# A change to a kernel

A Trainium2 kernel in raw Bass. Each change is traced through the code before it is run; then its result is given, and at the end why.

## The inputs

From the reference program:

~~~python
kernel_name = 'mk_cond_resid_d2_seqx_r4_114e7a'
~~~

The reference program's inputs, by name, type and shape:

~~~text
x: float32 [2, 1024, 256]
cond_1024: float32 [2, 256]
mask_Bx1x1xS_ff0: float32 [2, 1, 1, 1024]
L0_cond_Wx: float32 [256, 1024]
L0_cond_Wh: float32 [256, 1024]
L0_cond_b: float32 [1024]
L1_cond_c_attn_w: float32 [256, 768]
L1_cond_c_attn_b: float32 [768]
L1_cond_c_proj_w: float32 [256, 256]
L1_cond_c_proj_b: float32 [256]
L1_cond_uk_w: float32 [256, 256]
L1_cond_uk_b: float32 [256]
L1_cond_uv_w: float32 [256, 256]
L1_cond_uv_b: float32 [256]
~~~

## The kernel

This version passes the check below. Parts that the changes do not touch are left out, as marked.

~~~python
from contextlib import ExitStack
# ... lines 2 to 7 stand in the diff
AX = mybir.AxisListType.X
P = 128
BATCH, SEQ, D = 2, 1024, 256
HEADS, HDIM = 16, 16
KT = D // P
QUADS = 4
LANES = 32
GATES = 4
HALF = GATES * LANES
STEPS = 16
BLOCK = P
PHASES = SEQ // BLOCK
# ... lines 20 to 33 stand in the diff
            return ctx.enter_context(nc.sbuf_tensor(name, shape, dt))
        def bank(name):
# ... lines 36 to 42 stand in the diff
        bx = sb("bx", [P, GATES * D])
        condT = sb("condT", [P, KT, BATCH])
        cond4 = sb("cond4", [P, KT, BATCH, QUADS])
        Wqk = sb("Wqk", [P, TILES, 2, KT, P])
        Bqk = sb("Bqk", [2, TILES, 2, P])
        Wv = sb("Wv", [P, KT, TILES, P])
# ... lines 49 to 57 stand in the diff
        identh = sb("identh", [P, P], BF16)
        sel = sb("sel", [P, P])
        tri = sb("tri", [P, P])
        tri_t = sb("tri_t", [P, P])
# ... lines 62 to 75 stand in the diff
        VIMG = sb("VIMG", [QUADS, BODIES, P])
        wst = sb("wst", [P, 2, KT, P])
        bst = sb("bst", [2, 2, P])
# ... lines 79 to 87 stand in the diff
        junk = sb("junk", [P, QUADS, P])
        PT = sb("PT", [P, QUADS, PHASES, BLOCK])
        PTi = sb("PTi", [QUADS, BLOCK])
        oT = sb("oT", [P, BLOCK])
        rec = sb("rec", [P, BLOCK])
        OT = sb("OT", [P, BLOCK])
        OUT = [sb(f"out_rows{i}", [P, BATCH, D]) for i in range(2)]
        gp = [bank(f"gates_ps{b}") for b in range(KT)]
        S = [bank(f"scores_ps{j}") for j in range(QUADS)]
        PV = bank("pv_ps")
        misc = bank("misc_ps")
        def sems(text):
# ... lines 100 to 110 stand in the diff
        max0_done, max_done, mt_done, pv_ready, oT_ready, OT_ready = sems(
            "max0_done max_done mt_done pv_ready oT_ready OT_ready")
        g_ready, t_done, th_done, c_done, tc_done, h_done = [
            [sem(f"{name}{b}") for b in range(KT)]
            for name in ("g_ready", "t_done", "th_done", "c_done", "tc_done", "h_done")]
# ... lines 116 to 125 stand in the diff
            return BODIES * (ph - 1) + n
        def late_tiles_before(ph, n):
            return BODIES * (ph - 1 - CHUNK) + n
        def wait(eng, semaphore, count):
            if not (isinstance(count, int) and count <= 0):
# ... lines 131 to 146 stand in the diff
            for ph in range(1, PHASES + 1):
                body(ph, 0, int(ph < PHASES), 1, int(ph > 1))
                with eng.Fori(1, BODIES) as n:
                    body(ph, n, int(ph < PHASES), 1, 1)
            body(PHASES + 1, 0, 0, 0, 1)
        @block.sync
        def _(sp):
            for dst, source in LOADS:
                sp.dma_start(dst[:], source).then_inc(loaded, 16)
            sp.dma_start(bx[:, :], b_x.partition_broadcast(P)).then_inc(loaded, 16)
# ... lines 157 to 178 stand in the diff
                    sp.dma_start(x1st[:], X1[cur][:, :, batch, :]).then_inc(x1st_in, 16)
                    if B > 1:
# ... lines 181 to 190 stand in the diff
                                     kst[:, (B - 1) * BLOCK:B * BLOCK]).then_inc(k_stored, 16)
# ... lines 192 to 199 stand in the diff
                    sp.dma_start(vst[:, 0:B, :].rearrange("p k m -> p (k m)"),
# ... lines 201 to 207 stand in the diff
                    for b in range(BATCH):
                        sp.dma_start(out[b, i * BLOCK:(i + 1) * BLOCK, :], OUT[i % 2][:, b, :]).then_inc(out_stored, 16)
# ... lines 210 to 225 stand in the diff
                nc.gpsimd.tensor_copy(vimg_st[:], VIMG[:, n]).then_inc(vimg_ready, 1)
                pool.wait_ge(misc_ready, misc_use(ph, n, new, old, "img2") + 1)
                nc.gpsimd.tensor_copy(kimg_st[:], KIMG[:, (n + 1) % BODIES]).then_inc(kimg_ready, 1)
            bodies(pool, body)
        @block.tensor
        def _(pe):
            mm = nc.tensor.matmul
            def group(b, lhsT, rhs, start, stop):
                for j in range(QUADS):
                    lo = j * D + b * HALF
                    last = mm(gp[b][LANES * j:LANES * j + BATCH, 0:HALF], lhsT, rhs[:, lo:lo + HALF],
                              start=start, stop=stop, skip_group_check=True, tile_position=(0, LANES * j))
                return last
# ... lines 239 to 253 stand in the diff
                o = misc[:, BATCH * tile:BATCH * tile + BATCH]
                for k in range(KT):
# ... lines 256 to 262 stand in the diff
                last = mm(S[b][0:QUADS, :], ones_mask[0:1, 0, 0:QUADS], Buv[:].rearrange("p t m -> p (t m)"), start=False, stop=True)
            last.then_inc(img_mm, 1)
            pe.wait_ge(img_made, 2)
            pe.wait_ge(xp_in[0], 16)
            inject(0)
            def body(ph, n, lstm, new, old):
                t = BLOCK * ph + STEPS * n
                T = tiles_before(ph, n)
                cur, B = (ph - 1) % 2, ph
                Bold = ph if inner(n) else ph - 1
                mask_at = (B - 1) * BLOCK
                def open_misc(name):
# ... lines 275 to 292 stand in the diff
                            last = mm(PV[quad(j), 0:BLOCK], vst[:, kb, quad(j)], PT[:, j, kb, :],
                                      start=False, stop=kb == total - 1, skip_group_check=True,
                                      tile_position=(0, LANES * j))
                    return last
                for st in range(STEPS):
                    if lstm:
                        for k in range(KT):
                            pe.wait_ge(h_done[k], t + st + 1)
                            for b in range(KT):
# ... lines 302 to 390 stand in the diff
                        tile = (n - 1) % TILES if inner(n) else TILES - 1
                        mm(misc[:, 0:D], OT[:, :], Wp[:, tile, :], start=True, stop=True).then_inc(misc_ready, 1)
                    if lstm:
                        nxt = (st + 1) % STEPS
                        if nxt == 0:
                            pe.wait_ge(xp_in[0], 16 * (BODIES * ph + n + 2))
                        if nxt == STEPS // 2:
                            pe.wait_ge(xp_in[1], 16 * (BODIES * ph + n + 1))
# ... lines 399 to 403 left out
        def _(act):
# ... lines 405 to 407 left out
            nc.scalar.activation(kimg[:, :].rearrange("p (b t) -> p t b", b=BATCH),
                                 misc[:, 0:BODIES].rearrange("p (t b) -> p t b", b=BATCH), ACT.Copy).then_inc(img_copied, 1)
            def body(ph, n, lstm, new, old):
                t = BLOCK * ph + STEPS * n
# ... lines 412 to 424 stand in the diff
                        for b in range(KT):
                            act.wait_ge(t_done[b], t + st + 1)
                            nc.scalar.activation(
                                G[b][:, now, :, 0:GATES].rearrange("p r g -> p g r"),
                                Tsb[b][:, :].rearrange("p (g r) -> p g r", g=GATES)[:, :, 0:BATCH],
                                ACT.Tanh).then_inc(th_done[b], 1)
                        for b in range(KT):
# ... lines 432 to 461 stand in the diff
            v = nc.vector
            dve.wait_ge(loaded, N_LOAD)
            for w, of_sigmoids, of_tanh in ((Wx, 0.5, None), (Wh, 0.25, 0.5)):
                gates = w[:].rearrange("p k (m g c) -> p (k m) g c", g=GATES, c=LANES)
# ... lines 466 to 468 left out
            gates = bx[:, :].rearrange("p (m g c) -> p m g c", g=GATES, c=LANES)
            v.tensor_scalar(gates[:, :, 0:3, :], gates[:, :, 0:3, :], 0.5, None, ALU.mult).then_inc(scaled, 1)
            for b in range(KT):
                v.memset(xp_st[b][:, :], 0.0)
                v.memset(gp[b][:, :], 0.0)
                v.memset(G[b][:, :, :, ONES_AT:ONES_AT + 2], 1.0)
# ... lines 475 to 493 stand in the diff
            dve.wait_ge(img_mm, 2)
            for b in range(BATCH):
                last = v.tensor_tensor(VIMG[:, b * TILES:(b + 1) * TILES, :],
                                       S[b][0:QUADS, :].rearrange("p (t m) -> p t m", t=TILES),
                                       headr[:, :].unsqueeze(1).to_broadcast([QUADS, TILES, P]), ALU.mult)
            last.then_inc(img_made, 1)
# ... lines 500 to 505 stand in the diff
                    if full > 0:
                        last = v.reduce_max(mx[:, j, 2 + c // CHUNK:3 + c // CHUNK], S[j][:, 0:full * BLOCK], AX)
                    if full < CHUNK:
                        last = v.tensor_tensor_reduce(out=junk[:, j, :], in0=S[j][:, full * BLOCK:(full + 1) * BLOCK],
                                                      in1=tri[:, :], scale=1.0, scalar=NEG, op0=ALU.add, op1=ALU.max,
                                                      accum_out=mx[:, j, 1:2])
                    return last
                for st in range(STEPS):
                    now, nxt = st % 2, (st + 1) % 2
                    if lstm:
# ... lines 516 to 518 left out
                        for b in range(KT):
                            dve.wait_ge(th_done[b], t + st + 1)
                            for r in range(BATCH):
                                last = v.tensor_tensor_reduce(
                                    out=products[b][:, r, :].rearrange("p (a k) -> p a k", a=2),
                                    in0=G[b][:, now, r, :].rearrange("p (a k) -> p a k", a=2)[:, :, 0:2],
                                    in1=G[b][:, now, r, GATES - 1:C_AT + 1:C_AT - GATES + 1].unsqueeze(1).to_broadcast([P, 2, 2]),
                                    scale=0.5, scalar=0.0, op0=ALU.mult, op1=ALU.add,
                                    accum_out=G[b][:, nxt, r, C_AT:C_AT + 1])
                            last.then_inc(c_done[b], 1)
                        for b in range(KT):
# ... lines 530 to 552 stand in the diff
                        where = STEPS * n + half * STEPS // 2
                        for k in range(KT):
                            dve.wait_ge(h_done[k], at + STEPS // 2 + 1)
                        for b in range(BATCH):
                            last = v.scalar_tensor_tensor(
                                X1[ph % 2][:, :, b, bass.ds(where, STEPS // 2)],
# ... lines 559 to 582 stand in the diff
                        o = OUT[cur][:, (n - 1) // TILES, :] if inner(n) else OUT[1 - cur][:, BATCH - 1, :]
                        dve.wait_ge(misc_ready, misc_use(ph, n, new, old, "proj") + 1)
                        v.tensor_tensor(o, o, misc[:, 0:D], ALU.add).then_inc(misc_free, 1)
            bodies(dve, body)
def _positions():
    import numpy as np
    feature = np.array([[64 * (q // 32) + 32 * k + q % 32 for q in range(128)] for k in range(2)])
    column = np.array([256 * g + 64 * j + 32 * b + p for j in range(4) for b in range(2) for g in range(4) for p in range(32)])
    return feature, column
def kernel(**inputs):
    import numpy as np
# ... lines 594 to 596 left out
    g = {k: np.asarray(v) for k, v in inputs.items()}
# ... lines 598 to 604 left out
        for at, value in ones:
# ... lines 606 to 613 left out
    rows = in_slots(np.ascontiguousarray(g["L1_cond_c_proj_w"].T)).transpose(2, 1, 0)
    block = np.arange(P) // LANES
    arrays = {
# ... lines 617 to 620 left out
        "h0": by_feature(g["cond_1024"].T),
        "w_qk": w_qk.transpose(0, 3, 1, 2, 4),
        "b_qk": b_qk,
        "w_v": in_slots(by_feature(c_w[:, 2 * D:])),
        "b_v": in_slots(c_b[2 * D:], [(HDIM, 1.0)])[None],
        "w_p": rows[:, :, feature.reshape(-1)],
        "b_p": g["L1_cond_c_proj_b"][feature.reshape(-1)],
        "w_uk": in_slots(by_feature(g["L1_cond_uk_w"].T)),
        "b_uk": in_slots(g["L1_cond_uk_b"], [(MAX_ROW, 1.0)])[None],
        "w_uv": in_slots(by_feature(g["L1_cond_uv_w"].T)),
# ... lines 631 to 636 stand in the diff
        "head_col": (block[:, None] == np.arange(QUADS)).astype(np.float32),
        "head_row": (np.arange(QUADS)[:, None] == block).astype(np.float32),
    }
    arrays = {k: np.ascontiguousarray(v) for k, v in arrays.items()}
    nc = _bacc.Bacc("TRN2", target_bir_lowering=False, num_devices=1)
    args = {k: nc.dram_tensor(k, v.shape, _mybir.dt.float32, kind="ExternalInput").ap() for k, v in arrays.items()}
    out = nc.dram_tensor("out", (BATCH, SEQ, D), _mybir.dt.float32, kind="ExternalOutput").ap()
# ... lines 644 to 646 left out
    return rows.reshape(BATCH, SEQ, KT, QUADS, LANES).transpose(0, 1, 3, 2, 4).reshape(BATCH, SEQ, D)
~~~

## The check

Each version is built for the chip and then run in the instruction-level simulator with its race detector on. The run must end, and the outputs must be finite and agree with the reference within bounds. A version can fail by a data race, a semaphore race, a deadlock, NaN or inf, wrong values, a read of memory that it has not written, or a refusal by the build. The simulator fills memory that was never written with NaN and refuses most reads of bytes that still belong to an earlier tile.

## Change 1, to the kernel above

~~~diff
--- before.py
+++ after.py
@@ -2,6 +2,7 @@
 import concourse.bass as bass
 from concourse import mybir
 F32 = mybir.dt.float32
+F32R = mybir.dt.float32r
 BF16 = mybir.dt.bfloat16
 ALU = mybir.AluOpType
 ACT = mybir.ActivationFunctionType
@@ -20,14 +21,17 @@
 BODIES = BLOCK // STEPS
 TILES = HEADS // QUADS
 ROWS = STEPS // 2 * BATCH
+PARTS = 3
 CHUNK = 4
 XCH = P // BATCH
+PIECE = 256
+PIECES = GATES * D // PIECE
 MASK_ROW, MAX_ROW = HDIM, HDIM + 1
 NEG = -1e30
 ONES_AT, C_AT = GATES, 7
 SCALE = HDIM ** -0.5
 def lstm_attention(nc, x_t, wx, wh, b_x, h0, w_qk, b_qk, w_v, b_v, w_p, b_p, w_uk, b_uk, w_uv, b_uv,
-                   mask, ident_in, sel_in, tri_in, tri_t_in, head_col, head_row, out):
+                   mask, ident_in, pick_in, sel_in, tri_in, tri_t_in, head_col, head_row, out):
     ctx = ExitStack()
     with ctx:
         def sb(name, shape, dt=F32):
@@ -36,7 +40,8 @@
             return ctx.enter_context(nc.psum_tensor(name, [P, 512], F32))
         def sem(name):
             return ctx.enter_context(nc.semaphore(name))
-        xp_dram = nc.dram_tensor("gate_inputs", (SEQ * BATCH, GATES * D), F32, kind="Internal").ap()
+        xp_dram = nc.dram_tensor("gate_inputs", (SEQ * BATCH // ROWS, PARTS, ROWS, GATES * D), BF16,
+                                 kind="Internal").ap()
         xT = sb("xT", [P, KT, SEQ, BATCH])
         Wx = sb("Wx", [P, KT, GATES * D])
         Wh = sb("Wh", [P, KT, GATES * D])
@@ -49,9 +54,7 @@
         Bv = sb("Bv", [1, TILES, P])
         Wp = sb("Wp", [P, TILES, D])
         bp = sb("bp", [P, D])
-        Wuk = sb("Wuk", [P, KT, TILES, P])
         Buk = sb("Buk", [1, TILES, P])
-        Wuv = sb("Wuv", [P, KT, TILES, P])
         Buv = sb("Buv", [1, TILES, P])
         ones_mask = sb("ones_mask", [2, BATCH, SEQ])
         ident = sb("ident", [P, P])
@@ -62,14 +65,19 @@
         tri_th = sb("tri_th", [P, P], BF16)
         headc = sb("headc", [P, QUADS])
         headr = sb("headr", [QUADS, P])
-        xp_st = [sb(f"xp_st{i}", [P, GATES * D]) for i in range(2)]
+        xp_st = [sb(f"xp_st{i}", [P, GATES * D], BF16) for i in range(2)]
+        pick = sb("pick_rows", [P, ROWS], BF16)
+        pickf = sb("pick_rows_f32", [P, ROWS])
+        zero = sb("zero", [P, 1])
+        x_st = sb("x_st", [P, KT, XCH * BATCH])
         Tsb = [sb(f"gates_t{b}", [P, HALF]) for b in range(KT)]
         G = [sb(f"gates{b}", [P, 2, BATCH, 8]) for b in range(KT)]
         products = [sb(f"products{b}", [P, BATCH, 4]) for b in range(KT)]
         TC = [sb(f"tanh_c{b}", [P, BATCH]) for b in range(KT)]
         ring = sb("h2_ring", [P, STEPS, KT, BATCH])
         X1 = [sb(f"x1_{i}", [P, KT, BATCH, BLOCK]) for i in range(2)]
-        xps = sb("xps", [P, 2, 512])
+        xps = sb("xps", [P, GATES * D])
+        xp_parts = sb("xp_parts", [P, PARTS, GATES * D], BF16)
         kv_all = sb("kv_all", [P, BODIES, SEQ + PHASES * P])
         KIMG = sb("KIMG", [P, BODIES, QUADS])
         kimg = sb("kimg", [P, BODIES])
@@ -79,9 +87,13 @@
         x1st = sb("x1st", [P, KT, BLOCK])
         kst = sb("kst", [P, SEQ])
         vst = sb("vst", [P, PHASES, P])
+        Wuk = kst[:, :].rearrange("p (k t m) -> p k t m", k=KT, t=TILES)
+        Wuv = vst[:, :, :].rearrange("p (k t) m -> p k t m", k=KT)
         kimg_st = sb("kimg_st", [P, QUADS])
         vimg_st = sb("vimg_st", [QUADS, P])
         qT = sb("qT", [P, BLOCK])
+        q_r = sb("q_rounded", [P, BLOCK], F32R)
+        k_r = sb("k_rounded", [P, SEQ], F32R)
         qaug = sb("qaug", [P, BLOCK])
         mx = sb("mx", [P, QUADS, 4])
         MT = sb("MT", [P, P])
@@ -100,11 +112,11 @@
             return [sem(name) for name in text.split()]
         loaded, ones_set, scaled, ready = sems("loaded ones_set weights_scaled prologue_done")
         xp_mm, xp_add, img_mm, img_copied, img_made = sems("xp_mm xp_add img_mm img_copied img_made")
-        xp_out = [sem(f"xp_out{i}") for i in range(2)]
+        xp_split, xp_out, x_in = sems("xp_split xp_out x_in")
         xp_in = [sem(f"gate_inputs_in{i}") for i in range(2)]
         x1_evac, wst_in, x1st_in, kst_in, vst_in, k_stored, out_stored = sems(
             "x1_evac wst_in x1st_in kst_in vst_in k_stored out_stored")
-        bst_ready, kimg_ready, vimg_ready, vimg_used = sems("bst_ready kimg_ready vimg_ready vimg_used")
+        k_rounded, bst_ready, kimg_ready, vimg_ready, vimg_used = sems("k_rounded bst_ready kimg_ready vimg_ready vimg_used")
         misc_ready, misc_free = sems("misc_ready misc_free")
         p1_ready, p2_ready, exp_done = [[sem(f"{name}_{c}") for c in range(2)]
                                         for name in ("scores_ready", "scores_t_ready", "exp_done")]
@@ -116,10 +128,9 @@
         block = ctx.enter_context(nc.Block())
         LOADS = [(xT, x_t), (Wx, wx), (Wh, wh), (condT, h0), (Wqk, w_qk), (Bqk, b_qk), (Wv, w_v),
                  (Bv, b_v), (Wp, w_p), (Wuk, w_uk), (Buk, b_uk), (Wuv, w_uv), (Buv, b_uv),
-                 (ident, ident_in), (sel, sel_in), (tri, tri_in), (tri_t, tri_t_in),
+                 (ident, ident_in), (pickf, pick_in), (sel, sel_in), (tri, tri_in), (tri_t, tri_t_in),
                  (headc, head_col), (headr, head_row)]
         N_LOAD = 16 * (len(LOADS) + 3)
-        XPN = 2 * SEQ // XCH
         def inner(n):
             return 0 if isinstance(n, int) else 1
         def tiles_before(ph, n):
@@ -131,16 +142,18 @@
                 eng.wait_ge(semaphore, count)
         def misc_use(ph, n, new, old, name):
             first = not inner(n)
-            names = (["q", "k", "img1", "v"] + ["init"] * first + ["max"]) * new + ["sel"] * old + ["img2"] * new + ["proj"] * old
-            before = 8 * tiles_before(ph, n) + (ph - 1) + inner(n) - 2 * (not (ph == 1 and first))
+            names = ["xp"] * (ph < PHASES) + (["q", "k", "img1", "v"] + ["init"] * first + ["max"]) * new + ["sel"] * old + ["img2"] * new + ["proj"] * old
+            before = BODIES * ph + n if ph < PHASES else BODIES * PHASES
+            if ph > 0:
+                before = before + 8 * tiles_before(ph, n) + (ph - 1) + inner(n) - 2 * (not (ph == 1 and first))
             return before + names.index(name)
+        def wait_scores_read(eng, ph, n, j):
+            if (ph if inner(n) else ph - 1) > CHUNK:
+                eng.wait_ge(exp_done[1], QUADS * (late_tiles_before(ph, n) - 1) + j + 1)
+            else:
+                wait(eng, exp_done[0], QUADS * (tiles_before(ph, n) - 1) + j + 1)
         def chunks(blocks):
             return [(c, min(CHUNK, blocks - c)) for c in range(0, blocks, CHUNK)]
-        def wait_exps(eng, ph, n):
-            if (ph if inner(n) else ph - 1) > CHUNK:
-                eng.wait_ge(exp_done[1], late_tiles_before(ph, n))
-            else:
-                wait(eng, exp_done[0], tiles_before(ph, n))
         def bodies(eng, body):
             with eng.Fori(0, BODIES) as n:
                 body(0, n, 1, 0, 0)
@@ -157,22 +170,34 @@
             sp.dma_start(bp[:, :], b_p.partition_broadcast(P)).then_inc(loaded, 16)
             sp.wait_ge(ones_set, 1)
             sp.dma_start(ones_mask[1:2, :, :], mask).then_inc(loaded, 16)
-            for c in range(XPN):
-                sp.wait_ge(xp_add, c + 1)
-                sp.dma_start(xp_dram[c // 2 * P:(c // 2 + 1) * P, c % 2 * 512:(c % 2 + 1) * 512],
-                             xps[:, c % 2, :]).then_inc(xp_out[c % 2], 16)
-            for half in range(2):
-                sp.wait_ge(xp_out[half], 16 * (XPN // 2))
+            def store_gate_inputs(chunk, cols, pieces):
+                sp.wait_ge(xp_split, 4 * pieces)
+                for i in range(PARTS):
+                    sp.dma_start(xp_dram[bass.ds(chunk * (P // ROWS), P // ROWS), i, :, bass.ds(cols, PIECE)],
+                                 xp_parts[:, i, bass.ds(cols, PIECE)]).then_inc(xp_out, 16)
+            def stage_gate_inputs(half, group):
+                sp.dma_start(xp_st[half][0:PARTS * ROWS, :], xp_dram[group].rearrange("s r c -> (s r) c")).then_inc(xp_in[half], 16)
+            def stage_x(chunk):
+                sp.dma_start(x_st[:, :, :], xT[:, :, bass.ds(chunk * XCH, XCH), :].rearrange("p k t b -> p k (t b)")
+                             ).then_inc(x_in, 16)
+            for c in range(PIECES):
+                store_gate_inputs(0, c * PIECE, c + 1)
+            sp.wait_ge(xp_out, 16 * PARTS * PIECES)
             sp.wait_ge(ready, 1)
             for half in range(2):
-                sp.dma_start(xp_st[half][0:ROWS, :], xp_dram[half * ROWS:(half + 1) * ROWS, :]).then_inc(xp_in[half], 16)
+                stage_gate_inputs(half, half)
+            stage_x(1)
             sp.wait_ge(loaded, N_LOAD)
             sp.dma_start(wst[:], Wqk[:, 0]).then_inc(wst_in, 16)
             def body(ph, n, lstm, new, old):
                 t = BLOCK * ph + STEPS * n
                 T = tiles_before(ph, n)
                 cur, B = (ph - 1) % 2, ph
-                row = sp.snap((t + STEPS) % SEQ * BATCH) if lstm else None
+                if lstm:
+                    group = sp.snap((2 * (BODIES * ph + n) + 2) % (2 * PHASES * BODIES))
+                    chunk = sp.snap((2 * ph + 1 + n // PIECES) % (SEQ // XCH))
+                    cols = sp.snap(n % PIECES * PIECE)
+                    x_chunk = sp.snap((2 * ph + 1 + (n + 1) // PIECES) % (SEQ // XCH))
                 batch, next_tile = (sp.snap(n // TILES), sp.snap((n + 1) % TILES)) if inner(n) else (0, 1)
                 if new:
                     sp.wait_ge(x1_evac, 2 * BODIES * ph)
@@ -181,10 +206,15 @@
                         if not inner(n):
                             sp.wait_ge(k_stored, 16 * T)
                         if (B if inner(n) else B - 1) > CHUNK:
-                            sp.wait_ge(p2_ready[1], late_tiles_before(ph, n))
+                            sp.wait_ge(p2_ready[1], QUADS * late_tiles_before(ph, n))
                         else:
-                            sp.wait_ge(p2_ready[0], T)
+                            sp.wait_ge(p2_ready[0], QUADS * T)
                         sp.dma_start(kst[:, 0:(B - 1) * BLOCK], kv_all[:, n, 0:(B - 1) * BLOCK]).then_inc(kst_in, 16)
+                if lstm:
+                    store_gate_inputs(chunk, cols, BODIES * ph + n + PIECES + 1)
+                    sp.wait_ge(misc_ready, misc_use(ph, n, new, old, "xp") + 1)
+                    stage_x(x_chunk)
+                if new:
                     if B < PHASES:
                         sp.wait_ge(misc_free, misc_use(ph, n, new, old, "k") + 1)
                         sp.dma_start(kv_all[:, n, (B - 1) * BLOCK:B * BLOCK],
@@ -192,8 +222,9 @@
                     sp.wait_ge(misc_ready, misc_use(ph, n, new, old, "k") + 1)
                     sp.dma_start(wst[:], Wqk[:, next_tile]).then_inc(wst_in, 16)
                 if lstm:
+                    sp.wait_ge(xp_out, 16 * PARTS * (BODIES * ph + n + PIECES + 1))
                     sp.wait_ge(g_ready[1], t + STEPS // 2)
-                    sp.dma_start(xp_st[0][0:ROWS, :], xp_dram[bass.ds(row, ROWS), :]).then_inc(xp_in[0], 16)
+                    stage_gate_inputs(0, group)
                 if new:
                     sp.wait_ge(misc_free, misc_use(ph, n, new, old, "v") + 1)
                     wait(sp, pv_ready, T)
@@ -201,7 +232,7 @@
                                  kv_all[:, n, SEQ:SEQ + B * P]).then_inc(vst_in, 16)
                 if lstm:
                     sp.wait_ge(g_ready[1], t + STEPS)
-                    sp.dma_start(xp_st[1][0:ROWS, :], xp_dram[bass.ds(row + ROWS, ROWS), :]).then_inc(xp_in[1], 16)
+                    stage_gate_inputs(1, group + 1)
                 if old and not inner(n):
                     i = ph - 2
                     sp.wait_ge(misc_free, misc_use(ph, n, new, old, "proj") + 1)
@@ -210,16 +241,44 @@
             bodies(sp, body)
             sp.wait_ge(out_stored, 16 * BATCH * PHASES)
             sp.wait_ge(wst_in, 16 * (BODIES * PHASES + 1))
+            sp.wait_ge(xp_out, 16 * PARTS * (BODIES * PHASES + PIECES))
         @block.gpsimd
         def _(pool):
+            nc.gpsimd.memset(zero[:, :], 0.0)
             nc.gpsimd.memset(ones_mask[:], 1.0).then_inc(ones_set, 1)
+            pool.wait_ge(ones_set, 1)
+            def split(cols, pieces):
+                x, parts = xps[:, bass.ds(cols, PIECE)], [xp_parts[:, i, bass.ds(cols, PIECE)] for i in range(PARTS)]
+                wait(pool, xp_out, 16 * PARTS * (pieces - PIECES))
+                done = 4 * (pieces - 1)
+                zeros = zero[:, :].to_broadcast([P, PIECE])
+                tt = nc.gpsimd.tensor_tensor
+                tt(parts[0], x, zeros, ALU.add).then_inc(xp_split, 1)
+                pool.wait_ge(xp_split, done + 1)
+                tt(x, x, parts[0], ALU.subtract).then_inc(xp_split, 1)
+                pool.wait_ge(xp_split, done + 2)
+                tt(parts[1], x, zeros, ALU.add).then_inc(xp_split, 1)
+                pool.wait_ge(xp_split, done + 3)
+                tt(parts[2], x, parts[1], ALU.subtract).then_inc(xp_split, 1)
+            for c in range(PIECES):
+                pool.wait_ge(xp_add, c + 1)
+                split(c * PIECE, c + 1)
             pool.wait_ge(loaded, N_LOAD)
             pool.wait_ge(img_made, 2)
             nc.gpsimd.tensor_copy(bst[:], Bqk[:, 0]).then_inc(bst_ready, 1)
             nc.gpsimd.tensor_copy(kimg_st[:], KIMG[:, 0]).then_inc(kimg_ready, 1)
             def body(ph, n, lstm, new, old):
+                cols = pool.snap(n % PIECES * PIECE) if lstm else None
+                if lstm:
+                    pool.wait_ge(misc_free, misc_use(ph, n, new, 0, "xp") + 1)
+                    split(cols, BODIES * ph + n + PIECES + 1)
                 if not new:
                     return
+                if ph > 1:
+                    pool.wait_ge(kst_in, 16 * (tiles_before(ph, n) - BODIES + 1))
+                    old_keys = (ph - 1) * BLOCK
+                    nc.gpsimd.tensor_tensor(k_r[:, 0:old_keys], kst[:, 0:old_keys],
+                                            zero[:, :].to_broadcast([P, old_keys]), ALU.add).then_inc(k_rounded, 1)
                 pool.wait_ge(misc_ready, misc_use(ph, n, new, old, "k") + 1)
                 nc.gpsimd.tensor_copy(bst[:], Bqk[:, (n + 1) % TILES]).then_inc(bst_ready, 1)
                 wait(pool, vimg_used, tiles_before(ph, n))
@@ -239,15 +298,12 @@
             def inject(step):
                 half, k = divmod(step, STEPS // 2)
                 for b in range(KT):
-                    group(b, ident[:, BATCH * k:BATCH * k + BATCH], xp_st[half], True, False)
+                    group(b, pick[:, BATCH * k:BATCH * k + BATCH], xp_st[half], True, False)
             pe.wait_ge(scaled, 1)
-            for c in range(XPN):
-                if c >= QUADS:
-                    pe.wait_ge(xp_add, c - QUADS + 1)
+            for c in range(PIECES):
                 for k in range(KT):
-                    last = mm(S[c % QUADS][:, :],
-                              xT[:, k, c // 2 * XCH:(c // 2 + 1) * XCH, :].rearrange("p t b -> p (t b)"),
-                              Wx[:, k, c % 2 * 512:(c % 2 + 1) * 512], start=k == 0, stop=k == KT - 1)
+                    last = mm(S[c][:, 0:PIECE], xT[:, k, 0:XCH, :].rearrange("p t b -> p (t b)"),
+                              Wx[:, k, c * PIECE:(c + 1) * PIECE], start=k == 0, stop=k == KT - 1)
                 last.then_inc(xp_mm, 1)
             pe.wait_ge(ready, 1)
             for tile in range(TILES):
@@ -256,7 +312,7 @@
                     mm(o, Wuk[:, k, tile, :], condT[:, k, :], start=k == 0, stop=False, skip_group_check=True)
                 last = mm(o, Buk[:, tile, :], ones_mask[0:1, 0, 0:BATCH], start=False, stop=True, skip_group_check=True)
             last.then_inc(img_mm, 1)
-            pe.wait_ge(xp_add, XPN)
+            pe.wait_ge(xp_add, PIECES)
             for b in range(BATCH):
                 for k in range(KT):
                     mm(S[b][0:QUADS, :], cond4[:, k, b, :], Wuv[:, k].rearrange("p t m -> p (t m)"), start=k == 0, stop=False)
@@ -275,18 +331,14 @@
                     wait(pe, misc_free, misc_use(ph, n, new, old, name))
                 def quad(j):
                     return slice(LANES * j, LANES * (j + 1))
-                def scores_t(c, blocks, total):
-                    for kb in blocks:
-                        col = (kb - c) * BLOCK
-                        for j in range(QUADS):
-                            last = mm(S[j][:, col:col + BLOCK], kst[quad(j), kb * BLOCK:(kb + 1) * BLOCK],
-                                      qaug[quad(j), :], start=True, stop=kb != total - 1,
-                                      skip_group_check=True, tile_position=(LANES * j, 0))
+                def scores_t(c, j, total):
+                    for kb in range(c, min(c + CHUNK, total)):
+                        o = S[j][:, (kb - c) * BLOCK:(kb - c + 1) * BLOCK]
+                        last = mm(o, kst[quad(j), kb * BLOCK:(kb + 1) * BLOCK], qaug[quad(j), :], start=True,
+                                  stop=kb != total - 1, skip_group_check=True, tile_position=(LANES * j, 0))
                         if kb == total - 1:
-                            for j in range(QUADS):
-                                last = mm(S[j][:, col:col + BLOCK], identh[:, :], tri_th[:, :], start=False,
-                                          stop=True, skip_group_check=True)
-                    return last
+                            last = mm(o, identh[:, :], tri_th[:, :], start=False, stop=True, skip_group_check=True)
+                    last.then_inc(p2_ready[c // CHUNK], 1)
                 def values(blocks, total):
                     for kb in blocks:
                         for j in range(QUADS):
@@ -302,89 +354,93 @@
                                 last = group(b, ring[:, (st - 1) % STEPS, k, :], Wh[:, k], False, k == KT - 1)
                                 if k == KT - 1:
                                     last.then_inc(g_ready[b], 1)
-                    if st == 0 and old and Bold > CHUNK + 2:
-                        scores_t(CHUNK, range(CHUNK + 2, Bold), Bold).then_inc(p2_ready[1], 1)
-                    if st in (1, 2) and new:
-                        open_misc("q" if st == 1 else "k")
-                        if st == 1:
+                    if st in (0, 1) and old and Bold > CHUNK:
+                        pe.wait_ge(exp_done[0], QUADS * (T - 1) + 2 + st + 1)
+                        scores_t(CHUNK, 2 + st, Bold)
+                    if st in (0, 1) and lstm:
+                        if st == 0:
+                            open_misc("xp")
+                            pe.wait_ge(x_in, 16 * (BODIES * ph + n + 1))
+                        last = mm(misc[:, 0:PIECE], x_st[:, st, :], Wx[:, st, bass.ds(n % PIECES * PIECE, PIECE)],
+                                  start=st == 0, stop=st == KT - 1)
+                        if st == KT - 1:
+                            last.then_inc(misc_ready, 1)
+                    if st in (2, 3) and new:
+                        which = st - 2
+                        open_misc("k" if which else "q")
+                        if not which:
                             pe.wait_ge(wst_in, 16 * (T + 1))
                             pe.wait_ge(bst_ready, T + 1)
                             pe.wait_ge(x1_evac, 2 * BODIES * ph)
                         for k in range(KT):
-                            mm(misc[:, 0:BLOCK], wst[:, st - 1, k, :], X1[cur][:, k, n // TILES, :], start=k == 0, stop=False)
-                        mm(misc[:, 0:BLOCK], bst[:, st - 1, :], ones_mask[:, n // TILES, mask_at:mask_at + BLOCK],
+                            mm(misc[:, 0:BLOCK], wst[:, which, k, :], X1[cur][:, k, n // TILES, :], start=k == 0, stop=False)
+                        mm(misc[:, 0:BLOCK], bst[:, which, :], ones_mask[:, n // TILES, mask_at:mask_at + BLOCK],
                            start=False, stop=True).then_inc(misc_ready, 1)
-                    if st == 3 and new:
+                    if st == 4 and new:
                         open_misc("img1")
                         pe.wait_ge(kimg_ready, T + 1)
                         mm(misc[:, 0:QUADS], qT[:, :], kimg_st[:, :], start=True, stop=True).then_inc(misc_ready, 1)
                         if B > 1:
-                            pe.wait_ge(kst_in, 16 * (T - BODIES + 1))
-                        wait_exps(pe, ph, n)
-                    if new and (st == 3 or (st == 7 and B > CHUNK)):
-                        half = int(st == 7)
+                            pe.wait_ge(k_rounded, T - BODIES + 1)
+                    if new and (st == 4 or (st == 6 and B > CHUNK)):
+                        half = int(st == 6)
                         c, nb = chunks(B)[half]
                         if half:
                             pe.wait_ge(max0_done, late_tiles_before(ph, n) + 1)
                         for j in range(QUADS):
-                            last = mm(S[j][:, 0:nb * BLOCK], qT[quad(j), :], kst[quad(j), c * BLOCK:(c + nb) * BLOCK],
+                            if not half:
+                                wait_scores_read(pe, ph, n, j)
+                            last = mm(S[j][:, 0:nb * BLOCK], q_r[quad(j), :], k_r[quad(j), c * BLOCK:(c + nb) * BLOCK],
                                       start=True, stop=True, tile_position=(LANES * j, 0))
                         last.then_inc(p1_ready[half], 1)
-                    if st == 4 and new:
+                    if st == 5 and new:
                         open_misc("v")
                         pe.wait_ge(x1st_in, 16 * (T + 1))
                         for k in range(KT):
                             mm(misc[:, 0:P], x1st[:, k, :], Wv[:, k, n % TILES, :], start=k == 0, stop=False)
                         mm(misc[:, 0:P], ones_mask[0:1, 0, 0:BLOCK], Bv[:, n % TILES, :], start=False,
                            stop=True).then_inc(misc_ready, 1)
-                    if st == 5 and new and not inner(n):
+                    if st == 6 and new and not inner(n):
                         open_misc("init")
                         for b in range(BATCH):
                             for k in range(KT):
                                 lo = b * D + k * P
                                 last = nc.tensor.transpose(misc[:, lo:lo + P], X1[cur][:, k, b, :], ident[:, :])
                         last.then_inc(misc_ready, 1)
-                    if old and st in (5, 6, 8, 9):
-                        lo = {5: 0, 6: 2, 8: 4, 9: 6}[st]
-                        some = range(lo, min(lo + 2, Bold))
-                        if st == 5:
+                    if old and st in (7, 8, 9):
+                        lo, hi = {7: (0, 2), 8: (2, 5), 9: (5, 8)}[st]
+                        some = range(lo, min(hi, Bold))
+                        if st == 7:
                             pe.wait_ge(vimg_ready, T)
                             mm(PV[:, 0:BLOCK], vimg_st[:, :], PTi[:, :], start=True, stop=False,
                                skip_group_check=True).then_inc(vimg_used, 1)
-                            pe.wait_ge(exp_done[0], T)
+                            pe.wait_ge(exp_done[0], QUADS * T)
                             pe.wait_ge(vst_in, 16 * T)
-                        if st == 8 and some:
-                            pe.wait_ge(exp_done[1], late_tiles_before(ph, n))
+                        if st == 8 and Bold > CHUNK:
+                            pe.wait_ge(exp_done[1], QUADS * late_tiles_before(ph, n))
                         if some:
                             last = values(some, Bold)
                             if some[-1] == Bold - 1:
                                 last.then_inc(pv_ready, 1)
-                    if st == 11 and new:
+                    if st == 9 and new:
                         open_misc("max")
                         pe.wait_ge(mt_done, T + 1)
                         nc.tensor.transpose(misc[:, 0:P], MT[:, :], ident[:, :]).then_inc(misc_ready, 1)
-                    if st == 12 and old:
+                    if new and st in (10, 11, 12, 13):
+                        if st == 10:
+                            pe.wait_ge(misc_free, misc_use(ph, n, new, old, "max") + 1)
+                        scores_t(0, st - 10, B)
+                    if st == 10 and old:
                         open_misc("sel")
                         pe.wait_ge(oT_ready, T)
                         mm(misc[:, 0:BLOCK], sel[:, :], oT[:, :], start=True, stop=True).then_inc(misc_ready, 1)
-                    if new and st in (12, 13):
-                        if st == 12:
-                            pe.wait_ge(misc_free, misc_use(ph, n, new, old, "max") + 1)
-                        nb = min(CHUNK, B)
-                        some = range(0, min(2, nb)) if st == 12 else range(2, nb)
-                        if some:
-                            last = scores_t(0, some, B)
-                            if some[-1] == nb - 1:
-                                last.then_inc(p2_ready[0], 1)
                     if st == 14 and new:
                         open_misc("img2")
                         mm(misc[0:QUADS, 0:BLOCK], kimg_st[:, :], qaug[:, :], start=True,
                            stop=True).then_inc(misc_ready, 1)
-                    if new and st == 15 and B > CHUNK:
-                        pe.wait_ge(exp_done[0], T + 1)
-                        last = scores_t(CHUNK, range(CHUNK, min(CHUNK + 2, B)), B)
-                        if B <= CHUNK + 2:
-                            last.then_inc(p2_ready[1], 1)
+                    if new and st in (14, 15) and B > CHUNK:
+                        pe.wait_ge(exp_done[0], QUADS * T + st - 14 + 1)
+                        scores_t(CHUNK, st - 14, B)
                     if st == 15 and old:
                         open_misc("proj")
                         pe.wait_ge(OT_ready, T)
@@ -412,13 +468,11 @@
                 T = tiles_before(ph, n)
                 B = ph
                 Bold = ph if inner(n) else ph - 1
-                def exps(c, total, heads):
+                def exp(c, j, total, count):
                     nb = min(CHUNK, total - c)
-                    for j in heads:
-                        last = nc.scalar.activation(PT[:, j, c:c + nb, :].rearrange("p k q -> p (k q)"),
-                                                    S[j][:, 0:nb * BLOCK], ACT.Exp)
-                    if heads[-1] == QUADS - 1:
-                        last.then_inc(exp_done[c // CHUNK], 1)
+                    act.wait_ge(p2_ready[c // CHUNK], count)
+                    nc.scalar.activation(PT[:, j, c:c + nb, :].rearrange("p k q -> p (k q)"),
+                                         S[j][:, 0:nb * BLOCK], ACT.Exp).then_inc(exp_done[c // CHUNK], 1)
                 for st in range(STEPS):
                     now, nxt = st % 2, (st + 1) % 2
                     if lstm:
@@ -432,30 +486,30 @@
                             act.wait_ge(c_done[b], t + st + 1)
                             nc.scalar.activation(TC[b][:, :], G[b][:, nxt, :, C_AT], ACT.Tanh).then_inc(tc_done[b], 1)
                     if st in (0, 1) and old and Bold > CHUNK:
-                        if st == 0:
-                            act.wait_ge(p2_ready[1], late_tiles_before(ph, n))
-                        exps(CHUNK, Bold, (0, 1) if st == 0 else (2, 3))
-                    if st == 1 and new:
+                        exp(CHUNK, 2 + st, Bold, QUADS * (late_tiles_before(ph, n) - 1) + 2 + st + 1)
+                    if st == 2 and new:
                         act.wait_ge(misc_ready, misc_use(ph, n, new, old, "q") + 1)
+                        nc.scalar.activation(q_r[:, :], misc[:, 0:BLOCK], ACT.Copy, scale=SCALE)
                         nc.scalar.activation(qT[:, :], misc[:, 0:BLOCK], ACT.Copy, scale=SCALE).then_inc(misc_free, 1)
-                    if st == 2 and new:
+                    if st == 3 and new:
                         act.wait_ge(misc_ready, misc_use(ph, n, new, old, "k") + 1)
                         wait(act, k_stored, 16 * T if B < PHASES else 16 * BODIES * (PHASES - 1))
+                        nc.scalar.activation(k_r[:, (B - 1) * BLOCK:B * BLOCK], misc[:, 0:BLOCK], ACT.Copy)
                         nc.scalar.activation(kst[:, (B - 1) * BLOCK:B * BLOCK], misc[:, 0:BLOCK],
                                              ACT.Copy).then_inc(misc_free, 1)
-                    if st == 4 and new:
+                    if st == 5 and new:
                         act.wait_ge(misc_ready, misc_use(ph, n, new, old, "v") + 1)
                         nc.scalar.activation(kv_all[:, n, SEQ + (B - 1) * P:SEQ + B * P], misc[:, 0:P], ACT.Copy).then_inc(misc_free, 1)
                     if st == 9 and old:
                         act.wait_ge(pv_ready, T)
                         nc.scalar.activation(oT[:, :], PV[:, 0:BLOCK], ACT.Copy).then_inc(oT_ready, 1)
-                    if st in (13, 14) and new:
-                        if st == 13:
-                            act.wait_ge(p2_ready[0], T + 1)
-                        exps(0, B, (0, 1) if st == 13 else (2, 3))
+                    if st in (10, 11, 12, 13) and new:
+                        exp(0, st - 10, B, QUADS * T + st - 10 + 1)
                     if st == 14 and new:
                         act.wait_ge(misc_ready, misc_use(ph, n, new, old, "img2") + 1)
                         nc.scalar.activation(PTi[:, :], misc[0:QUADS, 0:BLOCK], ACT.Exp).then_inc(misc_free, 1)
+                    if st in (14, 15) and new and B > CHUNK:
+                        exp(CHUNK, st - 14, B, QUADS * late_tiles_before(ph, n) + st - 14 + 1)
             bodies(act, body)
         @block.vector
         def _(dve):
@@ -475,19 +529,17 @@
                 v.memset(G[b][:, 0, :, C_AT:C_AT + 1], 0.0)
             v.memset(MT[:, :], 0.0)
             v.tensor_copy(identh[:, :], ident[:, :])
-            v.tensor_copy(tri_th[:, :], tri_t[:, :])
+            v.tensor_copy(pick[:, :], pickf[:, :])
             for r in range(QUADS):
                 v.tensor_copy(cond4[:, :, :, r], condT[:, :, :])
             for k in range(KT):
                 v.tensor_scalar(ring[:, STEPS - 1, k, :], condT[:, k, :], 2.0, None, ALU.mult).then_inc(h_done[k], 1)
             v.memset(products[0][:, :, :], 0.0).then_inc(ready, 1)
             dve.wait_ge(scaled, 1)
-            for c in range(XPN):
+            for c in range(PIECES):
                 dve.wait_ge(xp_mm, c + 1)
-                if c >= 2:
-                    dve.wait_ge(xp_out[c % 2], 16 * (c // 2))
-                v.tensor_tensor(xps[:, c % 2, :], S[c % QUADS][:, :], bx[:, c % 2 * 512:(c % 2 + 1) * 512],
-                                ALU.add).then_inc(xp_add, 1)
+                cols = slice(c * PIECE, (c + 1) * PIECE)
+                v.tensor_tensor(xps[:, cols], S[c][:, 0:PIECE], bx[:, cols], ALU.add).then_inc(xp_add, 1)
             dve.wait_ge(img_copied, 1)
             v.tensor_tensor(KIMG[:, :, :], kimg[:, :].unsqueeze(2).to_broadcast([P, BODIES, QUADS]),
                             headc[:, :].unsqueeze(1).to_broadcast([P, BODIES, QUADS]), ALU.mult).then_inc(img_made, 1)
@@ -500,6 +552,7 @@
             def body(ph, n, lstm, new, old):
                 t = BLOCK * ph + STEPS * n
                 T = tiles_before(ph, n)
+                cols = dve.snap(n % PIECES * PIECE) if lstm else None
                 cur, B = (ph - 1) % 2, ph
                 def maxima(c, j):
                     full = min(CHUNK, B - 1 - c)
@@ -530,23 +583,36 @@
                             dve.wait_ge(tc_done[b], t + st + 1)
                             v.scalar_tensor_tensor(ring[:, st, b, :], G[b][:, now, :, 2], 1.0, TC[b][:, :],
                                                    ALU.add, ALU.mult).then_inc(h_done[b], 1)
-                    if st == 3 and new:
+                    if st == 1 and lstm:
+                        dve.wait_ge(misc_ready, misc_use(ph, n, new, old, "xp") + 1)
+                        dve.wait_ge(xp_split, 4 * (BODIES * ph + n + 1))
+                        v.tensor_tensor(xps[:, bass.ds(cols, PIECE)], misc[:, 0:PIECE], bx[:, bass.ds(cols, PIECE)],
+                                        ALU.add).then_inc(misc_free, 1)
+                    if st == 4 and new:
                         dve.wait_ge(p1_ready[0], T + 1)
                         dve.wait_ge(misc_ready, misc_use(ph, n, new, old, "img1") + 1)
                         v.tensor_copy(mx[:, :, 0], misc[:, 0:QUADS]).then_inc(misc_free, 1)
-                    if st in (3, 4, 5, 6) and new:
-                        last = maxima(0, st - 3)
-                        if st == 6 and B > CHUNK:
+                    if st in (4, 5) and new:
+                        for j in (0, 1) if st == 4 else (2, 3):
+                            last = maxima(0, j)
+                        if st == 5 and B > CHUNK:
                             last.then_inc(max0_done, 1)
-                        elif st == 6:
+                        elif st == 5:
                             last.then_inc(max_done, 1)
-                    if st == 5 and new and not inner(n):
+                    if st in (6, 7) and new and B > CHUNK:
+                        if st == 6:
+                            dve.wait_ge(p1_ready[1], late_tiles_before(ph, n) + 1)
+                            if B == CHUNK + 1:
+                                v.tensor_copy(mx[:, :, 3], mx[:, :, 0])
+                        for j in (0, 1) if st == 6 else (2, 3):
+                            last = maxima(CHUNK, j)
+                        if st == 7:
+                            last.then_inc(max_done, 1)
+                    if st == 6 and new and not inner(n):
                         dve.wait_ge(misc_ready, misc_use(ph, n, new, old, "init") + 1)
                         wait(dve, out_stored, 16 * BATCH * (ph - 2))
                         v.tensor_tensor(OUT[cur][:, :, :], misc[:, :].rearrange("p (b f) -> p b f", b=BATCH),
                                         bp[:, :].unsqueeze(1).to_broadcast([P, BATCH, D]), ALU.add).then_inc(misc_free, 1)
-                    if st == 7 and new and B > CHUNK:
-                        dve.wait_ge(p1_ready[1], late_tiles_before(ph, n) + 1)
                     if lstm and st in (7, 15):
                         half = int(st == 15)
                         at = t + half * STEPS // 2
@@ -559,24 +625,20 @@
                                 ring[:, half * STEPS // 2:(half + 1) * STEPS // 2, :, b].rearrange("p t k -> p k t"), 0.5,
                                 xT[:, :, bass.ds(at, STEPS // 2), b], ALU.mult, ALU.add)
                         last.then_inc(x1_evac, 1)
-                    if st in (7, 8, 9, 10) and new and B > CHUNK:
-                        last = maxima(CHUNK, st - 7)
-                        if st == 10:
-                            last.then_inc(max_done, 1)
-                    if st == 10 and new:
+                    if st == 8 and new:
                         dve.wait_ge(max_done, T + 1)
                         parts = 2 + (B > 1) + (B > CHUNK + 1)
                         v.tensor_reduce(MT[:, MAX_ROW::LANES], mx[:, :, 0:parts], AX, ALU.max,
                                         negate=True).then_inc(mt_done, 1)
-                    if st == 11 and new:
+                    if st == 9 and new:
                         dve.wait_ge(misc_ready, misc_use(ph, n, new, old, "max") + 1)
                         v.tensor_tensor(qaug[:, :], qT[:, :], misc[:, 0:BLOCK], ALU.add).then_inc(misc_free, 1)
-                    if st == 12 and old:
+                    if st == 10 and old:
                         dve.wait_ge(misc_ready, misc_use(ph, n, new, old, "sel") + 1)
                         v.reciprocal(rec[:, 0:BLOCK // 2], misc[:, 0:BLOCK // 2])
-                    if st == 13 and old:
+                    if st == 11 and old:
                         v.reciprocal(rec[:, BLOCK // 2:], misc[:, BLOCK // 2:BLOCK]).then_inc(misc_free, 1)
-                    if st == 14 and old:
+                    if st == 12 and old:
                         dve.wait_ge(misc_free, misc_use(ph, n, new, old, "sel") + 1)
                         v.tensor_tensor(OT[:, :], oT[:, :], rec[:, :], ALU.mult).then_inc(OT_ready, 1)
                     if st == 15 and old:
@@ -631,6 +693,7 @@
         "b_uv": in_slots(g["L1_cond_uv_b"], [(HDIM, 1.0)])[None],
         "mask": g["mask_Bx1x1xS_ff0"].reshape(1, BATCH, SEQ),
         "ident_in": np.eye(P, dtype=np.float32),
+        "pick_in": ((np.arange(P)[:, None] % ROWS == np.arange(ROWS)) & (np.arange(P)[:, None] < PARTS * ROWS)).astype(np.float32),
         "sel_in": ((np.arange(P)[:, None] % LANES == HDIM) & (block[:, None] == block)).astype(np.float32),
         "tri_in": np.where(np.arange(P)[None] > np.arange(P)[:, None], np.float32(NEG), np.float32(0)),
         "tri_t_in": np.where(np.arange(P)[:, None] > np.arange(P)[None], np.float32(NEG), np.float32(0)),
~~~

### Trace

1. Hunks in order.
- Constants: F32R, PARTS=3, PIECE=256, PIECES=1024/256=4. The signature gains `pick_in`.
- `xp_dram` becomes bf16 groups of [3, 16, 1024].
- `Wuk` and `Wuv` become views of `kst` and `vst`. `xp_st` becomes bf16.
- New buffers are `pick`, `pickf`, `zero`, `x_st`, full-width `xps`, `xp_parts`, `q_r` and `k_r`.
- Semaphores: `xp_split`, one `xp_out`, `x_in`, `k_rounded`. LOADS gains `pickf`. `misc_use` gains "xp". `wait_scores_read` replaces `wait_exps`.
- SP: piecewise stores, staging of groups and of `x_st`.
- Pool: three-way split, rounding of old keys into `k_r`.
- PE: `pick` injection, one input projection per body, per-head `scores_t`, steps moved.
- ACT: per-head `exp`, writes of `q_r` and `k_r`.
- DVE: the prologue copy into `tri_th` is replaced by a copy into `pick`; "xp" add; maxima moved.
- Host: `pick_in` array.

2. Space. Removed: `Wuk` and `Wuv` 2*4096 = 8192 bytes, `xp_st` 2*2048 = 4096, in all 12288. Added: `xp_parts` 6144, `pick` 32, `pickf` 64, `zero` 4, `x_st` 1024, `q_r` 512, `k_r` 4096, in all 11876. `xps` stays at 4096. Net is -412 bytes per partition, so the fit is no worse than before.

3. Aliases. Does anything overwrite `Wuk` in `kst` before PE has read it? The first `kst` write is ACT in phase 1, step 3, after `misc_ready` for "k", which PE raises after its prologue matmuls. SP's `kst` load needs B > 1. `vst` is first loaded after `misc_free` of "v". `Wuk` is 2*4*128 = 1024 floats, exactly `kst`; `Wuv` is the same over `vst`. The aliases hold.

4. Count of misc uses. Body ph=0, n=5: before = 5. Body ph=1, n=0: 16+0+0+0 = 16, with "xp" at 16 and "q" at 17. Body ph=1, n=1: 17 + 8 + 0 + 1 - 2 = 24. Body (1,0) uses xp, q, k, img1, v, init, max, img2 = 8 uses, so 16+8 = 24. It matches. At ph=8 the xp part is 128. PE opens them at steps 0, 2, 3, 4, 5, 6, 9, 10, 14, 15, the order of `names`.

5. Split pieces. Let u = 16*ph+n. DVE rewrites `xps` piece u%4 after `xp_split` >= 4*(u+1), which is the end of the split of ordinal u, the last use of those columns. Pool then splits with pieces = u+5 and waits for `xp_out` >= 48*(u+1). Could several stores in flight meet that count by mixture? For u=0, twelve DMAs raise `xp_out`. Pool also waits for `misc_free` of "xp", behind DVE, behind PE's `pe.wait_ge(x_in, 16 * (BODIES * ph + n + 1))`, and `stage_x(1)` was issued after `sp.wait_ge(xp_out, 16 * PARTS * PIECES)`. So all 192 have arrived. For later u, `x_in` number u+1 was issued in body u-1, after body u-2 had waited for 48*(u+3). The full counts stand behind it.

6. `x_st` reuse: SP waits for `misc_ready` of this body's "xp" before `stage_x`, so both matmuls have read it. The next chunk index for n=3 is 2ph+1+(4//4) = 2ph+2, right. Staging groups 2u+2 and 2u+3 follow `xp_out` >= 48*(u+5). Chunk 1, groups 8 to 15, is first needed at u=3, which waits for 8 pieces: four of chunk 0 and four of chunk 1. Exact.

7. Rounded keys. Pool writes `k_r` old columns after the tile's `kst_in`; SP issued that load after `p2_ready` of the previous tile, which PE raises behind the previous reads of `k_r`. ACT writes column block B-1, disjoint from Pool's, after `misc_ready` "k" of this tile. PE reads after `k_rounded`, and through `open_misc("img1")` it has waited on `misc_free` of "k". In phase 1 only ACT's block is read. Pool touches SBUF only. `q_r` and `k_r` are both F32R, and their row tiles go to different banks S[j].

8. Score banks. `wait_scores_read` for the late case asks 4*(late-1)+j+1 of `exp_done[1]`, the previous tile's head j. Within a tile, step 14 needs `exp_done[0]` >= 4T+1, raised by ACT at its step 10. Steps 0 and 1 need 4(T-1)+3 and +4, raised at ACT's steps 12 and 13 of the tile before. Every wait points backwards, so no cycle shows.

9. New operands and their writers. `pick`: `v.tensor_copy(pick[:, :], pickf[:, :])`, with `pickf` in LOADS. `xp_st` rows 48 up are zeroed by memset, and `pick_in` is zero there. `zero`: memset, then `pool.wait_ge(ones_set, 1)` behind it. Summing the three bf16 parts with 1.0 weights restores the fp32 value.

10. The removed line in that same place: `v.tensor_copy(tri_th[:, :], tri_t[:, :])`. Is `tri_th` still read? Yes: `last = mm(o, identh[:, :], tri_th[:, :], start=False, stop=True, skip_group_check=True)`. Is there another writer? `tri_th` is still declared as its own buffer, `sb("tri_th", [P, P], BF16)`. LOADS fills `(tri_t, tri_t_in)` only. The DVE prologue prints `identh`, `pick`, `cond4`, `ring` and `products` after `MT`, with no copy to `tri_th`. Pool's prologue writes `zero`, `ones_mask`, the splits, `bst` and `kimg_st`. The two omitted lines in the weight loop stand among scalings of `Wx` and `Wh`. No printed line writes it.

11. First trip: phase 1, n=0, step 10, `scores_t(0, 0, 1)`: kb=0 equals total-1, so the mask matmul runs at once, streaming 128x128 bf16 elements never written. Every tile of every phase does this, on every schedule.

12. Weighing. The space, counts, semaphore order and aliases close. The unwritten `tri_th` read is certain and comes before any output is stored. The forecast is a read of never-written memory at the first diagonal-mask matmul.

Verdict before the run: it reads memory that it has not written, or goes out of bounds (chance of passing: 3 in 100).

### Result

The version read memory that it had not written, or went out of bounds.

~~~text
RuntimeError: Attempt to read data for sbuf tensor tri_th (id: 26) accessed memory that's uninitialized
~~~

## Trying a fix

Steps 10 and 11 already found this fault. The message's `tri_th` is the bf16 mask tile that `scores_t` reads and whose DVE copy from `tri_t` the change removed; id 26 is that tensor's own number. The prologue must write it before `ready`.

~~~diff
--- before.py
+++ after.py
@@ -530,4 +530,5 @@
             v.memset(MT[:, :], 0.0)
             v.tensor_copy(identh[:, :], ident[:, :])
+            v.tensor_copy(tri_th[:, :], tri_t[:, :])
             v.tensor_copy(pick[:, :], pickf[:, :])
             for r in range(QUADS):
~~~

The restored copy fills all of `tri_th` after the `loaded` wait and before DVE raises `ready`, which PE awaits before its bodies. The copy into `pick` stays. No buffer, semaphore or count changes, so space is unaffected. The remaining risk is a second fault that the early stop hid, in the new rounding, the per-head score hand-offs or the numerical bounds; the traced counts make that the smaller share. Chance of passing: 87 in 100.

The patched version passed the check.

The run confirms that the missing writer was the only fault this check meets; the patched version was not run on a chip. The patch cures it: `tri_th` again holds the mask before DVE raises `ready`. It adds no wait and gives up no part of the change, since the copy into `pick` stays. The new `pick` and `xp_st` path passed together with it, not alone.

## Why change 1 failed

The deciding rule is the check's stated one, that never-written memory may as a rule not be read. The missing writer comes from the code. Before the change, the DVE prologue copy in front of the `ready` increment, which PE waits for, protected the mask matmul.

A chip would be harmed too (not run): the causal mask added to the transposed scores would be whatever bytes SBUF held, not 0 and `NEG`.

The trace in hindsight. The forecast of the trace was right, and step 10 decided it by looking for another writer of `tri_th`; step 11 gave the first read.

False steps: step 4, "16+0+0+0 = 16, with "xp" at 16 and "q" at 17": `BODIES` is 128/16 = 8, so these are 8, 8 and 9. Body (1,1) gives 9+8+0+1-2 = 16, not 24, against 8+8 = 16, and the phase 8 xp part is 64, not 128. Step 5, "u = 16*ph+n": it is 8*ph+n. Step 10, "The two omitted lines": lines 466 to 468 are three, and closing them rested on a guess, which the message now settles.

By step 11 the failing run stopped in the first tile of phase 1: the orders of steps 5 and 6 had run only up to there, and those of steps 7 and 8 had hardly begun. The patched version ran to the end under the race detector, and no fault showed in them.

To carry over. When a change swaps one prologue copy for another, search for every remaining reader of the old destination and name its writer. A loaded fp32 source such as `tri_t` does not fill its bf16 copy `tri_th`.
